# A change to a kernel

A Trainium2 kernel in raw Bass. Each change is traced through the code before it is run; then its result is given, and at the end why.

## The inputs

From the reference program:

~~~python
kernel_name = 'mk_vit_tower_d1_tok_img1024_r4_ebd50e'
~~~

The reference program's inputs, by name, type and shape:

~~~text
x: float32 [64, 3, 256, 256]
L0_tok_scharr: float32 [2, 1, 3, 3]
L0_attn_w: float32 [256]
L0_attn_u: float32 [256]
L0_attn_time_mix_k: float32 [1, 1, 256]
L0_attn_time_mix_v: float32 [1, 1, 256]
L0_attn_time_mix_r: float32 [1, 1, 256]
L0_attn_Wk: float32 [256, 256]
L0_attn_Wv: float32 [256, 256]
L0_attn_Wr: float32 [256, 256]
L0_attn_Wo: float32 [256, 256]
L0_ffn_Wg: float32 [8, 256]
L0_ffn_ln_scale: float32 [8, 256]
L0_ffn_ln_bias: float32 [8, 256]
L0_ffn_W1: float32 [8, 256, 64]
L0_ffn_b1: float32 [8, 64]
L0_ffn_W2: float32 [8, 64, 256]
L0_ffn_b2: float32 [8, 256]
~~~

## The kernel

This version passes the check below. Parts that the changes do not touch are left out, as marked.

~~~python
import concourse.bass as bass
from concourse import mybir
from contextlib import ExitStack
F32 = mybir.dt.float32
F32R = mybir.dt.float32r
BF16 = mybir.dt.bfloat16
ALU = mybir.AluOpType
ACT = mybir.ActivationFunctionType
AXIS_X = mybir.AxisListType.X
GRAY_WEIGHTS = (0.2989, 0.587, 0.114)
LN_EPS = 1e-5
NEVER = -1e38
BONUS_CAP = 40.0
MASK_OUT = -float(2 ** 40)
GRAY, EDGE, WKV, PROJ, FFN = range(5)
RESULTS_AHEAD = 2
UNROLL = 4
class Step:
    def __init__(self, j, u, pairs):
        self.j, self.u, self.pairs = j, u, pairs
    def has(self, stage):
        return not isinstance(self.j, int) or 0 <= UNROLL * self.j + self.u - stage < self.pairs
    def buf(self, stage, n=2):
        return (self.u - stage) % n
    def count(self, stage, per_pair, k, back=0):
        v = self.j * (UNROLL * per_pair) + (per_pair * (self.u - stage - back) + k)
        return min(max(0, v), per_pair * self.pairs) if isinstance(v, int) else v
    def dma_count(self, stage, dmas, n=2, back=0):
        v = self.j * (UNROLL // n * 16 * dmas) + 16 * dmas * ((self.u - stage - back) // n + 1)
        return max(0, v) if isinstance(v, int) else v
    def results(self, k, back=0):
        return RESULTS_AHEAD + self.count(FFN, 2, k, back)
def vision_layer(nc, x, scharr, w, u, time_mix_k, time_mix_v, time_mix_r, Wk, Wv, Wr, Wo,
                 Wg, ln_scale, ln_bias, W1, b1, W2, b2, out):
    B, NCOL, T, D = x.shape
    E, _, H = W1.shape
    P = 128
    PAIRS = B // 2
    HALF = T // P
    CH = D // P
    NB = HALF * 2
    NM = E * H // P
    assert T == 256 and D == 256 and NCOL == 3 and E == 8 and E * H == 512
    assert PAIRS % UNROLL == 0 and PAIRS // UNROLL >= 2
    ROW_W, ROW_U, ROW_TM = 0, 2, (4, 6, 8)
    ROW_SCALE, ROW_BIAS, ROW_B1 = 10, 10 + E * CH, 10 + 2 * E * CH
    ROWS = ROW_B1 + NM
    x_planes = x.rearrange("n c h w -> (n c) h w")
    gray_halo_dram = nc.dram_tensor("gray_halo_dram", [2, P, D + 2], F32).ap()
    with ExitStack() as ctx:
        def sb(name, shape, dt=F32):
            return ctx.enter_context(nc.sbuf_tensor(name, shape, dt))
        def sem(name):
            return ctx.enter_context(nc.semaphore(name))
# ... lines 55 to 59 left out
        edge = [sb(f"edge{i}", [P, NB, D]) for i in range(4)]
# ... lines 61 to 73 left out
        den = sb("den", [P, NB, T])
        abs_a = den[:, :, :].rearrange("p (h i) t -> p h (i t)", h=HALF)
        rwkv_hi, rwkv_lo = [sb(f"rwkv_{part}", [P, NB, T], F32R) for part in ("hi", "lo")]
# ... lines 77 to 91 left out
        best = sb("best", [P, NB])
        rank = sb("rank", [P, NB, E])
        best_rank = sb("best_rank", [P, NB])
        ident = sb("ident", [P, P])
# ... lines 96 to 98 left out
        band_halo = sb("band_halo", [P, 2 * HALF, P], F32R)
        params = sb("params", [P, ROWS])
        w_hi, w_lo = [[sb(f"w_{n}_{p}", [P, CH, D], F32R) for n in "kvro"] for p in ("hi", "lo")]
        wg_parts = sb("wg_parts", [P, CH, 2 * E], F32R)
        w1_hi, w1_lo = [sb(f"w1_{n}", [P, CH, E * H], F32R) for n in ("hi", "lo")]
        b1_full = sb("b1_full", [P, NM])
        w2_sb = sb("w2_sb", [P, NM, D])
        b2_parts = sb("b2_parts", [P, D], BF16)
        mask_rows = sb("mask_rows", [P, E * H], BF16)
        exp_w = sb("exp_w", [P, CH])
        neg_exp_w = sb("neg_exp_w", [P, CH])
        cap_less_u = sb("cap_less_u", [P, CH])
        cap = sb("cap", [P, 1])
        eps = sb("eps", [P, 2])
        descending = sb("descending", [P, E])
        scharr_all = sb("scharr_all", [P, 18])
        scharr_dj = sb("scharr_dj", [P, 6])
        scharr_hi = sb("scharr_hi", [P, 6], F32R)
        scharr_lo = sb("scharr_lo", [P, 6], F32R)
        w_raw = [(gate, bonus)[i // 2][:, 2 * (i % 2):2 * (i % 2) + 2, :] for i in range(4)]
        wg_raw = den[0:E, 0, :]
        params_raw = den[0:ROWS, 1, 0:P]
        b2_raw = den[:, 2, :]
        b2_rest = den[:, 3, :]
        b2_mid = den_state[:, 0, 0:128].bitcast(BF16)
        w1_raw = hidden[:, 0:2, :, :].rearrange("p a b c -> p a (b c)")
        halo_planes = v_sb[:, 0:3, :]
        halo_gray = v_sb[:, 3, :]
        halo_hi, halo_lo = [t[:, 0, :, :].rearrange("p i t -> p (i t)")[:, 0:D + 2]
                            for t in (normed2_hi, normed2_lo)]
        w1_scaled = resid[0][:, :, :].rearrange("p (a b) d -> p a (b d)", a=CH)
        shift = normed2[:, 0:3, 0:P]
        band = normed[:, 0:3, :].rearrange("p a (b m) -> p (a b) m", b=2)
        bank = [ctx.enter_context(nc.psum_tensor(f"bank{i}", [P, 512], F32)) for i in range(8)]
        logits_parts = bank[7][:, 0:NB * 2 * E].rearrange("p (b e) -> p b e", b=NB)
        route_ps = bank[2][:, 0:256].bitcast(BF16)
        BANK_EDGE, BANK_WO, BANK_K, BANK_V, BANK_R = (0, 1, 2, 3), (4, 5), (6, 7), (0, 1), (7, 0)
        BANK_HIDDEN, BANK_NORMED2, BANK_Y, BANK_NORMED = (3, 4, 5, 6), (1, 2), (3, 4), (5, 6)
        planes_in = [sem(f"planes_in{i}") for i in range(2)]
        s_params_in, s_scharr_in, s_scharr_dj_in = sem("params_in"), sem("scharr_in"), sem("scharr_dj_in")
        s_w_in, s_wg_in, s_w1_in, s_w2_in = sem("w_in"), sem("wg_in"), sem("w1_in"), sem("w2_in")
        s_b2_in, s_halo_planes_in = sem("b2_in"), sem("halo_planes_in")
        s_cleared, s_built = sem("cleared"), sem("built")
        s_dve_setup, s_act_setup, s_pe_setup = sem("dve_setup"), sem("act_setup"), sem("pe_setup")
        halo_in = sem("halo_in")
# ... lines 144 to 164 left out
        s_normed_i = (s_normed, s_normed2)
        s_logits_sum = sem("logits_sum")
        s_logits, s_best, s_hits, s_ranked, s_best_rank, s_route, s_route_ps, s_route_t = [sem(n) for n in (
            "logits", "best_done", "hits", "ranked", "best_rank_done", "route", "route_ps", "route_t")]
        s_hidden_ps, s_hidden, s_y_ps, s_result = [sem(n) for n in (
            "hidden_ps", "hidden_done", "y_ps", "result_done")]
        def run_steps(eng, step):
            for i in range(UNROLL):
                step(Step(0, i, PAIRS))
            with eng.Fori(1, PAIRS // UNROLL) as j:
                for i in range(UNROLL):
                    step(Step(j, i, PAIRS))
            for i in range(UNROLL):
                step(Step(PAIRS // UNROLL, i, PAIRS))
        block = ctx.enter_context(nc.Block())
        @block.sync
        def _(sp):
            def load_planes(j, c, buf):
                for half in range(HALF):
                    first = j * (UNROLL * 6) + 6 * c
                    src = x_planes[bass.ds(first, 6), half * P:(half + 1) * P, :]
                    sp.dma_start(planes[buf][:, 2 * half:2 * half + 2, :, :].rearrange("p i c w -> p (i c) w"),
                                 src.rearrange("n p w -> p n w")).then_inc(planes_in[buf], 16)
            sp.dma_start(scharr_all[:, :], scharr.rearrange("o i h w -> (o i h w)")
                         .partition_broadcast(P)).then_inc(s_scharr_in, 16)
            rows = [(ROW_W, w.rearrange("(r c) -> r c", c=P)), (ROW_U, u.rearrange("(r c) -> r c", c=P))]
            rows += [(r, t.rearrange("a b (r c) -> (a b r) c", c=P))
                     for r, t in zip(ROW_TM, (time_mix_k, time_mix_v, time_mix_r))]
            rows += [(ROW_SCALE, ln_scale.rearrange("e (r c) -> (e r) c", c=P)),
                     (ROW_BIAS, ln_bias.rearrange("e (r c) -> (e r) c", c=P)),
                     (ROW_B1, b1.rearrange("e h -> (e h)").rearrange("(r c) -> r c", c=P))]
            for r, src in rows:
                sp.dma_start(params_raw[r:r + src.shape[0], :], src).then_inc(s_params_in, 16)
            for i in range(3):
                sp.dma_start(halo_planes[:, i, :], x[:, i, P - 1:P + 1, :].rearrange("n r w -> n r w")
                             ).then_inc(s_halo_planes_in, 16)
            for i in range(3):
                sp.dma_start(scharr_dj[32 * i:32 * i + 3, :], scharr.rearrange("o i h w -> w (o i h)"),
                             allow_slow_non_contiguous=True).then_inc(s_scharr_dj_in, 16)
            for src, dst in zip((Wk, Wv, Wr, Wo), w_raw):
                sp.dma_start(dst, src.rearrange("(a p) c -> p a c", p=P)).then_inc(s_w_in, 16)
            sp.dma_start(w1_raw[:, 0, :].rearrange("p (e h) -> p e h", e=E),
                         W1[:, 0:P, :].rearrange("e p h -> p e h")).then_inc(s_w1_in, 16)
            sp.dma_start(w1_raw[:, 1, :].rearrange("p (e h) -> p e h", e=E),
                         W1[:, P:2 * P, :].rearrange("e p h -> p e h")).then_inc(s_w1_in, 16)
            sp.dma_start(wg_raw, Wg).then_inc(s_wg_in, 16)
            sp.wait_ge(s_cleared, 1)
            for i in range(3):
                sp.dma_start(b2_raw[32 * i:32 * i + E, :], b2).then_inc(s_b2_in, 16)
            sp.dma_start(w2_sb[:, :, :], W2.rearrange("e h d -> (e h) d").rearrange("(m p) d -> p m d", p=P)
                         ).then_inc(s_w2_in, 16)
            sp.wait_ge(s_cleared, 2)
            sp.wait_ge(s_dve_setup, 4)
            for i in range(4):
                part, rows = i // 2, slice(64 * (i % 2), 64 * (i % 2) + 64)
                sp.dma_start(gray_halo_dram[part, rows, :], (halo_hi, halo_lo)[part][rows, :].bitcast(F32)
                             ).then_inc(stored[i], 16)
            for i in range(4):
                sp.wait_ge(stored[i], 16)
            sp.wait_ge(s_built, 1)
            def step(at):
                if at.has(GRAY):
                    b = at.buf(GRAY)
                    sp.wait_ge(s_gray, at.count(GRAY, 1, 1, back=2))
                    load_planes(at.j, at.u, b)
                    sp.wait_ge(s_edge_ps, at.count(GRAY, 4, 4, back=1))
                    for i, part in enumerate((0, 0, 1)):
                        row = at.j * (UNROLL * 4) + 4 * at.u
                        src = bass.AP(gray_halo_dram.tensor, part * P * (D + 2) + row * (D + 2),
                                      [[1, 3], [D + 2, 4], [1, D]])
                        dst = halo[32 * i:32 * i + 3, :, :, :].bitcast(F32).rearrange("p i r w -> p (i r) w")
                        sp.dma_start(dst, src).then_inc(halo_in, 16)
                if at.has(FFN):
                    b = at.buf(FFN, 4)
                    for half in range(HALF):
                        sp.wait_ge(s_result, at.results(half + 1))
                        first = at.j * (UNROLL * 2) + 2 * (at.u - FFN)
                        dst = out[bass.ds(first, 2), half * P:(half + 1) * P, :].rearrange("n p w -> p n w")
                        sp.dma_start(dst, edge[b][:, 2 * half:2 * half + 2, :]).then_inc(stored[b], 16)
            run_steps(sp, step)
            for i in range(4):
                sp.wait_ge(stored[i], 16 + 16 * HALF * PAIRS // 4)
        @block.gpsimd
        def _(pool):
            pool.memset(b2_raw, 0.0).then_inc(s_cleared, 1)
            for t in (halo_hi, halo_lo):
                pool.memset(t[:, 0:1].bitcast(F32), 0.0)
                pool.memset(t[:, D + 1:D + 2].bitcast(F32), 0.0)
            pool.memset(shift, 0.0).then_inc(s_cleared, 1)
            pool.wait_ge(s_cleared, 2)
            for di in range(3):
                pool.affine_select(out=shift[:, di, :], in_=shift[:, di, :], compare_op=ALU.not_equal, fill=1.0,
                                   base=1 - di, pattern=[[-1, P]], channel_multiplier=1).then_inc(s_cleared, 1)
            pool.memset(mask_rows[:, :], MASK_OUT).then_inc(s_cleared, 1)
            pool.wait_ge(s_cleared, 6)
            pool.affine_select(out=mask_rows[:, :], in_=mask_rows[:, :], compare_op=ALU.is_ge, fill=0.0,
                               base=96 * H, pattern=[[1, E * H]], channel_multiplier=-H).then_inc(s_cleared, 1)
            pool.wait_ge(s_cleared, 7)
            pool.affine_select(out=mask_rows[:, :], in_=mask_rows[:, :], compare_op=ALU.is_ge, fill=0.0,
                               base=H - 1 - 96 * H, pattern=[[-1, E * H]], channel_multiplier=H).then_inc(s_cleared, 1)
            pool.memset(halo[:, :, :, :].bitcast(F32), 0.0)
            for g in (gray_hi, gray_lo):
                pool.memset(g[:, :, 0:1].bitcast(F32), 0.0)
                pool.memset(g[:, :, D + 1:D + 2].bitcast(F32), 0.0)
            pool.memset(normed_t[:, :, 0:1], 0.0)
            pool.memset(max_state[:, :, 0:1], NEVER)
            for t in (fresh, decay):
                pool.memset(t[:, :, 0:1], 0.0)
            for e in range(E):
                pool.memset(descending[:, e:e + 1], float(E - e))
            pool.memset(cap[:, :], BONUS_CAP)
            pool.memset(eps[:, 0:1], LN_EPS)
            pool.memset(eps[:, 1:2], LN_EPS * LN_EPS)
            pool.memset(band_halo[:, :, :].bitcast(F32), 0.0)
            pool.memset(b2_parts[:, :], 0.0)
            pool.memset(route[:, :, :], 0.0).then_inc(s_built, 1)
        @block.vector
        def _(dve):
            own = [0]
            def done(ins):
                own[0] += 1
                ins.then_inc(s_dve_setup, 1)
                dve.wait_ge(s_dve_setup, own[0])
            dve.wait_ge(s_halo_planes_in, 48)
            done(dve.tensor_scalar(halo_gray, halo_planes[:, 0, :], GRAY_WEIGHTS[0], None, ALU.mult))
            for i in (1, 2):
                done(dve.scalar_tensor_tensor(out=halo_gray, in0=halo_planes[:, i, :], scalar=GRAY_WEIGHTS[i],
                                              in1=halo_gray, op0=ALU.mult, op1=ALU.add))
            dve.wait_ge(s_act_setup, 1)
            done(dve.tensor_tensor(halo_lo[:, 1:D + 1], halo_gray, halo_hi[:, 1:D + 1].bitcast(F32), ALU.subtract))
            dve.wait_ge(s_scharr_in, 16)
            dve.wait_ge(s_scharr_dj_in, 48)
            dve.wait_ge(s_cleared, 5)
            done(dve.tensor_scalar(scharr_all[:, :], scharr_all[:, :], 0.5, None, ALU.mult))
            for i in range(3):
# ... lines 300 to 322 left out
            done(dve.tensor_tensor(band_lo[:, :, :], band, band_hi[:, :, :].bitcast(F32), ALU.subtract))
            dve.wait_ge(s_built, 1)
            for half, (col, di) in enumerate(((P - 1, 2), (0, 0))):
                for c in range(2):
                    for i, part in enumerate((scharr_hi, scharr_lo, scharr_hi)):
                        rows = slice(32 * i, 32 * i + 3)
                        dve.tensor_copy(band_halo[rows, 2 * half + c, col:col + 1],
                                        part[rows, 3 * c + di:3 * c + di + 1].bitcast(F32))
            dve.wait_ge(s_pe_setup, 1)
            done(dve.tensor_copy(params[:, :], bank[0][:, 0:ROWS]))
            dve.tensor_scalar(cap_less_u[:, :], params[:, ROW_U:ROW_U + CH], -1.0, BONUS_CAP, ALU.mult, ALU.add)
            dve.wait_ge(s_act_setup, 2)
            done(dve.tensor_scalar(neg_exp_w[:, :], exp_w[:, :], -1.0, None, ALU.mult))
            dve.wait_ge(s_w1_in, 32)
            for ct in range(CH):
                cols = params[:, ROW_SCALE + ct:ROW_BIAS:CH]
                done(dve.tensor_tensor(w1_scaled[:, ct, :].rearrange("p (e h) -> p e h", e=E),
                                       w1_raw[:, ct, :].rearrange("p (e h) -> p e h", e=E),
                                       cols.unsqueeze(2).to_broadcast([P, E, H]), ALU.mult))
            done(dve.tensor_copy(w1_hi[:, :, :], w1_scaled))
            done(dve.tensor_tensor(w1_lo[:, :, :], w1_scaled, w1_hi[:, :, :].bitcast(F32), ALU.subtract))
            dve.wait_ge(s_b2_in, 48)
            b2_high = b2_parts[:, :]
            done(dve.tensor_copy(b2_mid, b2_raw))
            done(dve.tensor_tensor(b2_rest, b2_raw, b2_mid, ALU.subtract))
            done(dve.tensor_copy(b2_high[0:E, :], b2_mid[0:E, :]))
            done(dve.tensor_copy(b2_mid, b2_rest))
            done(dve.tensor_copy(b2_high[32:32 + E, :], b2_mid[32:32 + E, :]))
            done(dve.tensor_tensor(b2_rest, b2_rest, b2_mid, ALU.subtract))
            done(dve.tensor_copy(b2_high[64:64 + E, :], b2_rest[64:64 + E, :]))
            dve.wait_ge(s_pe_setup, 3)
            for i in range(4):
                hi, lo = [t[i][:, :, :].rearrange("p a d -> p (a d)") for t in (w_hi, w_lo)]
                scale = 0.5 if i == 3 else 1.0
                done(dve.tensor_scalar(hi, bank[1 + i][:, :], scale, None, ALU.mult))
                dve.scalar_tensor_tensor(out=lo, in0=bank[1 + i][:, :], scalar=scale, in1=hi.bitcast(F32),
                                         op0=ALU.mult, op1=ALU.subtract)
            wg_t = bank[5][:, 0:CH * E].rearrange("p (c e) -> p c e", c=CH)
            done(dve.tensor_copy(wg_parts[:, :, 0:E], wg_t))
            dve.tensor_tensor(wg_parts[:, :, E:2 * E], wg_t, wg_parts[:, :, 0:E].bitcast(F32), ALU.subtract)
            dve.wait_ge(s_pe_setup, 4)
            for m in range(NM):
                for i in range(2):
                    rows = slice(64 * i, 64 * i + 64)
                    col = m * E + 2 * m + i
                    ins = dve.tensor_tensor(b1_full[rows, m:m + 1], bank[6][rows, col:col + 1],
                                            params[rows, ROW_B1 + m:ROW_B1 + m + 1], ALU.add)
            done(ins)
            dve.tensor_copy(best[:, 0:1], cap[:, :]).then_inc(s_result, RESULTS_AHEAD)
            def layer_norm_moments(i, src):
                for b in range(NB):
                    ins = dve.bn_stats(stats[i][:, b, :], src[:, b, :])
                ins.then_inc(s_stats[i], 1)
            def aggregate(i):
                for b in range(NB):
                    ins = dve.bn_aggr(moments[i][:, b, :], stats[i][:, b, :])
                ins.then_inc(s_moments[i], 1)
            def residual(half, at):
                dve.wait_ge(s_wo_ps, at.count(PROJ, 2, half + 1))
                dve.tensor_tensor(resid[at.buf(PROJ)][:, 2 * half:2 * half + 2, :], pair_view(bank[BANK_WO[half]]),
                                  edge[at.buf(PROJ, 4)][:, 2 * half:2 * half + 2, :], ALU.add
                                  ).then_inc(s_resid, 1)
            def edge_sum(half, at):
                dve.wait_ge(s_abs, at.count(EDGE, 4, 2 * half + 2))
                hh = edge[at.buf(EDGE, 4)][:, 2 * half:2 * half + 2, :].rearrange("p i w -> p (i w)")
                dve.tensor_tensor(hh, hh, abs_a[:, half, :], ALU.add).then_inc(s_edge, 1)
            def step(at):
                if at.has(FFN):
                    dve.wait_ge(s_logits, at.count(FFN, 1, 1))
                    dve.tensor_reduce(logits[:, :, :], logits_parts.rearrange("p b (n e) -> p b e n", n=2),
                                      AXIS_X, ALU.add).then_inc(s_logits_sum, 1)
                if at.has(EDGE):
                    edge_sum(0, at)
# ... lines 396 to 400 left out
                if at.has(WKV):
# ... lines 402 to 410 left out
                    for ct in range(CH):
                        dve.wait_ge(s_max, at.count(WKV, 2, 1 + ct))
                        dve.tensor_tensor(gap[:, 2 * ct:2 * ct + 2, :], pair_view(bank[BANK_K[ct]]),
                                          max_state[:, 2 * ct:2 * ct + 2, 0:T], ALU.subtract).then_inc(s_gap, 1)
                if at.has(EDGE):
                    dve.wait_ge(s_edge, at.count(EDGE, 2, 2))
                    layer_norm_moments(0, edge[at.buf(EDGE, 4)])
                if at.has(FFN):
                    dve.wait_ge(s_logits_sum, at.count(FFN, 1, 1))
                    dve.tensor_reduce(best[:, :], logits[:, :, :], AXIS_X, ALU.max).then_inc(s_best, 1)
                    dve.wait_ge(s_best, at.count(FFN, 1, 1))
                    dve.tensor_tensor(rank[:, :, :], logits[:, :, :],
# ... lines 423 to 503 left out
                if at.has(WKV):
                    dve.wait_ge(s_num, at.count(WKV, 1, 1))
                    dve.wait_ge(s_gate, at.count(WKV, 2, 2))
                    dve.scalar_tensor_tensor(out=bonus[:, :, :], in0=gate[:, :, :], scalar=1.0, in1=bonus[:, :, :],
                                             op0=ALU.add, op1=ALU.mult).then_inc(s_gated, 1)
                if at.has(GRAY):
                    dve.wait_ge(s_gray_hi, at.count(GRAY, 1, 1))
                    dve.tensor_tensor(gray_lo[:, :, 1:D + 1], gray[:, :, :], gray_hi[:, :, 1:D + 1].bitcast(F32),
                                      ALU.subtract).then_inc(s_gray_lo, 1)
                if at.has(FFN):
                    dve.wait_ge(s_resid, at.count(FFN, 2, 2))
                    for half in range(HALF):
                        dve.wait_ge(s_y_ps, at.count(FFN, 2, half + 1))
                        dve.tensor_tensor(edge[at.buf(FFN, 4)][:, 2 * half:2 * half + 2, :],
                                          pair_view(bank[BANK_Y[half]]), resid[at.buf(FFN)][:, 2 * half:2 * half + 2, :],
                                          ALU.add).then_inc(s_result, 1)
                if at.has(WKV):
                    dve.wait_ge(s_gated, at.count(WKV, 1, 1))
                    dve.wait_ge(s_recip, at.count(WKV, 1, 1))
                    dve.tensor_tensor(rwkv, bonus[:, :, :], den[:, :, :], ALU.mult).then_inc(s_rwkv, 1)
                if at.has(EDGE):
                    dve.wait_ge(s_normed_t, at.count(EDGE, 2, 2))
                    dve.tensor_tensor(step_diff[:, :, :], normed_t[:, :, 1:T + 1], normed_t[:, :, 0:T],
                                      ALU.subtract).then_inc(s_diff, 1)
                if at.has(WKV):
                    dve.wait_ge(s_rwkv_hi, at.count(WKV, 1, 1))
# ... lines 530 to 540 left out
            def mix(i, at):
                for ct in range(CH):
                    seg = slice(2 * ct, 2 * ct + 2)
                    ins = dve.scalar_tensor_tensor(
                        out=mixed[i][:, seg, :], in0=step_diff[:, seg, :],
                        scalar=params[:, ROW_TM[i] + ct:ROW_TM[i] + ct + 1],
                        in1=normed_t[:, seg, 0:T], op0=ALU.mult, op1=ALU.add)
                ins.then_inc(s_mixed, 1)
            def mixed_rest(i, stage, at):
                dve.wait_ge(s_mixed_hi, at.count(stage, 3, i + 1))
                dve.wait_ge(s_proj_ps, at.count(stage, 6, 2 * i + 2, back=1))
                dve.tensor_tensor(mixed_lo[i][:, :, :], mixed[i], mixed_hi[i][:, :, :].bitcast(F32), ALU.subtract
                                  ).then_inc(s_mixed_lo, 1)
            def flat(t):
                return t[:, :, :].rearrange("p s t -> p (s t)")
            def pair_view(ps):
                return ps[:, :].rearrange("p (i w) -> p i w", i=2)
            run_steps(dve, step)
        @block.scalar
        def _(act):
            act.wait_ge(s_dve_setup, 3)
            act.activation(halo_hi[:, 1:D + 1], halo_gray, ACT.Copy).then_inc(s_act_setup, 1)
            act.wait_ge(s_dve_setup, 13)
            act.activation(exp_w[:, :], params[:, ROW_W:ROW_W + CH], ACT.Exp).then_inc(s_act_setup, 1)
            def reciprocal_std(i, stage, at):
                act.wait_ge(s_moments[i], at.count(stage, 1, 1))
                act.activation(log_var[i][:, :], moments[i][:, :, 1], ACT.Ln, bias=eps[:, i:i + 1],
                               scale=1.0 if i == 0 else 1.0 + LN_EPS).then_inc(s_log_var[i], 1)
                act.wait_ge(s_log_var[i], at.count(stage, 1, 1))
                act.activation(rstd[i][:, :], log_var[i][:, :], ACT.Exp, scale=-0.5).then_inc(s_rstd[i], 1)
            def absolute(half, at):
                b = at.buf(EDGE, 4)
                act.wait_ge(s_rwkv, at.count(PROJ, 1, 1))
                act.wait_ge(stored[b], 16 + at.dma_count(FFN, 2, n=4, back=1))
                for c, dst in enumerate((abs_a[:, half, :], edge[b][:, 2 * half:2 * half + 2, :]
                                         .rearrange("p i w -> p (i w)"))):
                    act.wait_ge(s_edge_ps, at.count(EDGE, 4, 2 * half + c + 1))
                    act.activation(dst, bank[BANK_EDGE[2 * half + c]][:, :], ACT.Abs).then_inc(s_abs, 1)
            def step(at):
                if at.has(EDGE):
                    absolute(0, at)
# ... lines 582 to 593 left out
                if at.has(WKV):
# ... lines 595 to 609 left out
                    act.wait_ge(s_fresh_arg, at.count(WKV, 1, 1))
                    act.activation(fresh[:, :, 1:T + 1], fresh[:, :, 1:T + 1], ACT.Exp, scale=-1.0).then_inc(s_exps, 1)
                    act.wait_ge(s_decay_arg, at.count(WKV, 1, 1))
                    act.activation(decay[:, :, 1:T + 1], decay[:, :, 1:T + 1], ACT.Exp, scale=-1.0
# ... lines 614 to 632 left out
                if at.has(FFN):
                    for m in range(NM):
                        act.wait_ge(s_hidden_ps, at.count(FFN, 4, m + 1))
                        act.activation(hidden[:, m, :, :], pair_view(bank[BANK_HIDDEN[m]]), ACT.Gelu,
                                       bias=b1_full[:, m:m + 1]).then_inc(s_hidden, 1)
                if at.has(WKV):
                    act.wait_ge(s_mixed_lo, at.count(WKV, 3, 3))
# ... lines 640 to 660 left out
                if at.has(WKV):
                    act.preload_act_table_set("natural_log_exp_and_others")
                    act.wait_ge(s_den, at.count(WKV, 1, 1))
                    act.activation(den[:, :, :], den[:, :, :], ACT.Ln).then_inc(s_log_den, 1)
                    act.wait_ge(s_log_den, at.count(WKV, 1, 1))
                    act.activation(den[:, :, :], den[:, :, :], ACT.Exp, scale=-1.0).then_inc(s_recip, 1)
                if at.has(EDGE):
                    act.wait_ge(s_mixed, at.count(EDGE, 3, 3, back=1))
# ... lines 669 to 679 left out
            def mixed_high(i, stage, at):
                act.wait_ge(s_proj_ps, at.count(stage, 6, 2 * i + 2, back=1))
                act.wait_ge(s_mixed, at.count(stage, 3, i + 1))
                act.activation(mixed_hi[i][:, :, :], mixed[i], ACT.Copy).then_inc(s_mixed_hi, 1)
            def gate_of(ct, at):
                act.wait_ge(s_proj_ps, at.count(WKV, 6, 5 + ct))
                act.activation(gate[:, 2 * ct:2 * ct + 2, :], pair_view(bank[BANK_R[ct]]), ACT.Tanh, scale=0.5
                               ).then_inc(s_gate, 1)
            def copy_v(ct, at):
                act.wait_ge(s_proj_ps, at.count(WKV, 6, 3 + ct))
                act.activation(v_sb[:, 2 * ct:2 * ct + 2, :], pair_view(bank[BANK_V[ct]]), ACT.Copy
                               ).then_inc(s_v, 1)
            def pair_view(ps):
                return ps[:, :].rearrange("p (i w) -> p i w", i=2)
            act.wait_ge(s_dve_setup, SETUP_OPS)
            run_steps(act, step)
        @block.tensor
        def _(pe):
            pe.wait_ge(s_dve_setup, 6)
            pe.wait_ge(s_params_in, 16 * 8)
            pe.transpose(bank[0][:, 0:ROWS], params_raw, ident[0:ROWS, 0:ROWS]).then_inc(s_pe_setup, 1)
            pe.wait_ge(s_w_in, 64)
            for i in range(4):
                for ct in range(CH):
                    for dt in range(CH):
                        ins = pe.transpose(bank[1 + i][:, ct * D + dt * P:ct * D + (dt + 1) * P],
                                           w_raw[i][:, dt, ct * P:(ct + 1) * P], ident[:, :])
            ins.then_inc(s_pe_setup, 1)
            pe.wait_ge(s_wg_in, 16)
            for ct in range(CH):
                ins = pe.transpose(bank[5][:, ct * E:(ct + 1) * E], wg_raw[:, ct * P:(ct + 1) * P], ident[0:E, 0:E])
            ins.then_inc(s_pe_setup, 1)
            pe.wait_ge(s_w1_in, 32)
            pe.wait_ge(s_dve_setup, 13)
            for m in range(NM):
                for ct in range(CH):
                    ins = pe.matmul(bank[6][:, m * E:(m + 1) * E], w1_raw[:, ct, m * P:(m + 1) * P],
                                    params[:, ROW_BIAS + ct:ROW_B1:CH], start=(ct == 0), stop=(ct == CH - 1))
            ins.then_inc(s_pe_setup, 1)
            pe.wait_ge(s_w2_in, 16)
            pe.wait_ge(s_dve_setup, SETUP_OPS)
            pe.wait_ge(s_cleared, 8)
            def project(at, i, ct, dst):
                for kt in range(CH):
                    for n, (weights, part) in enumerate(((w_hi, mixed_hi), (w_lo, mixed_hi), (w_hi, mixed_lo))):
                        ins = pe.matmul(dst[:, :], weights[i][:, kt, ct * P:(ct + 1) * P],
                                        part[i][:, 2 * kt:2 * kt + 2, :].rearrange("p i t -> p (i t)"),
                                        start=(kt == 0 and n == 0), stop=(kt == CH - 1 and n == 2))
                ins.then_inc(s_proj_ps, 1)
            def step(at):
                if at.has(EDGE):
                    pe.wait_ge(s_gray_lo, at.count(EDGE, 1, 1))
                    pe.wait_ge(halo_in, at.count(EDGE, 48, 48))
                    for n in range(2 * HALF):
# ... lines 734 to 738 left out
                        else:
                            pe.wait_ge(s_result, at.results(1, back=1))
                        ps = bank[BANK_EDGE[n]]
                        for dj in range(3):
# ... lines 743 to 747 left out
                        pe.matmul(ps[:, :], band_halo[:, 2 * half + c, :], halo[:, :, 1 - half, :],
                                  start=False, stop=True).then_inc(s_edge_ps, 1)
                if at.has(WKV):
                    pe.wait_ge(s_mixed_lo, at.count(WKV, 3, 1))
# ... lines 752 to 761 left out
                if at.has(PROJ):
                    pe.wait_ge(s_rwkv_lo, at.count(PROJ, 1, 1))
                    pe.wait_ge(s_result, at.results(2, back=1))
                    output_projection(0, at)
                    pe.wait_ge(s_normed_t, at.count(EDGE, 2, 1, back=1))
                    output_projection(1, at)
                if at.has(FFN):
                    pe.wait_ge(s_normed2_lo, at.count(FFN, 2, 2))
                    for m in range(NM):
                        ps = bank[BANK_HIDDEN[m]]
                        if m == 0:
                            pe.wait_ge(s_abs, at.count(EDGE, 4, 4))
                            pe.wait_ge(s_result, at.results(1, back=1))
                        elif m < 3:
                            pe.wait_ge(s_resid, at.count(PROJ, 2, m))
# ... lines 777 to 794 left out
                        for n in ([], [0, 1], [2], [3])[m]:
                            pe.matmul(bank[BANK_HIDDEN[n]][:, :], mask_rows[:, n * P:(n + 1) * P],
                                      route_t[:, :, :].rearrange("p i t -> p (i t)"),
                                      start=False, stop=True).then_inc(s_hidden_ps, 1)
                if at.has(WKV):
                    pe.wait_ge(s_mixed_lo, at.count(WKV, 3, 3))
# ... lines 801 to 843 left out
            def transposed(src, n, ct):
                for i in range(2):
                    for half in range(HALF):
                        col = i * T + half * P
                        ins = pe.transpose(bank[n][:, col:col + P], src[:, 2 * half + i, ct * P:(ct + 1) * P],
                                           ident[:, :])
                return ins
            def output_projection(half, at):
                for i in range(2):
                    for kt in range(CH):
                        for n, (part, weights) in enumerate(((rwkv_hi, w_hi), (rwkv_hi, w_lo), (rwkv_lo, w_hi))):
                            ins = pe.matmul(bank[BANK_WO[half]][:, i * D:(i + 1) * D],
                                            part[:, 2 * kt + i, half * P:(half + 1) * P], weights[3][:, kt, :],
                                            start=(kt == 0 and n == 0), stop=(kt == CH - 1 and n == 2))
                ins.then_inc(s_wo_ps, 1)
            run_steps(pe, step)
SETUP_OPS = 31
_INS = ['x', 'L0_tok_scharr', 'L0_attn_w', 'L0_attn_u', 'L0_attn_time_mix_k', 'L0_attn_time_mix_v',
        'L0_attn_time_mix_r', 'L0_attn_Wk', 'L0_attn_Wv', 'L0_attn_Wr', 'L0_attn_Wo', 'L0_ffn_Wg',
        'L0_ffn_ln_scale', 'L0_ffn_ln_bias', 'L0_ffn_W1', 'L0_ffn_b1', 'L0_ffn_W2', 'L0_ffn_b2']
_OUTS = [((64, 256, 256), 'float32')]
def kernel(**inputs):
    import numpy as _np
# ... lines 867 to 871 left out
    for name in _INS:
        a = _np.ascontiguousarray(inputs[name])
        arrays[f"in_{name}_dram"] = a
        args.append(nc.dram_tensor(f"in_{name}_dram", a.shape, _mybir.dt.from_np(a.dtype), kind="ExternalInput").ap())
    for i, (shape, dtype) in enumerate(_OUTS):
        dt = _mybir.dt.from_np(_np.dtype(dtype))
        args.append(nc.dram_tensor(f"out_{i}_dram", shape, dt, kind="ExternalOutput").ap())
# ... lines 879 to 883 left out
~~~

## The check

Each version is built for the chip and then run in the instruction-level simulator with its race detector on. The run must end, and the outputs must be finite and agree with the reference within bounds. A version can fail by a data race, a semaphore race, a deadlock, NaN or inf, wrong values, a read of memory that it has not written, or a refusal by the build. The simulator fills memory that was never written with NaN and refuses most reads of bytes that still belong to an earlier tile.

## Change 1, to the kernel above

~~~diff
--- before.py
+++ after.py
@@ -18,6 +18,8 @@
 class Step:
     def __init__(self, j, u, pairs):
         self.j, self.u, self.pairs = j, u, pairs
+    def first(self):
+        return isinstance(self.j, int) and UNROLL * self.j + self.u == 0
     def has(self, stage):
         return not isinstance(self.j, int) or 0 <= UNROLL * self.j + self.u - stage < self.pairs
     def buf(self, stage, n=2):
@@ -116,10 +118,10 @@
         scharr_hi = sb("scharr_hi", [P, 6], F32R)
         scharr_lo = sb("scharr_lo", [P, 6], F32R)
         w_raw = [(gate, bonus)[i // 2][:, 2 * (i % 2):2 * (i % 2) + 2, :] for i in range(4)]
-        wg_raw = den[0:E, 0, :]
-        params_raw = den[0:ROWS, 1, 0:P]
-        b2_raw = den[:, 2, :]
-        b2_rest = den[:, 3, :]
+        wg_raw = edge[3][0:E, 0, :]
+        params_raw = edge[3][0:ROWS, 1, 0:P]
+        b2_raw = edge[3][:, 2, :]
+        b2_rest = edge[3][:, 3, :]
         b2_mid = den_state[:, 0, 0:128].bitcast(BF16)
         w1_raw = hidden[:, 0:2, :, :].rearrange("p a b c -> p a (b c)")
         halo_planes = v_sb[:, 0:3, :]
@@ -133,7 +135,12 @@
         logits_parts = bank[7][:, 0:NB * 2 * E].rearrange("p (b e) -> p b e", b=NB)
         route_ps = bank[2][:, 0:256].bitcast(BF16)
         BANK_EDGE, BANK_WO, BANK_K, BANK_V, BANK_R = (0, 1, 2, 3), (4, 5), (6, 7), (0, 1), (7, 0)
+        BANK_W = (5, 6, 4, 7)
         BANK_HIDDEN, BANK_NORMED2, BANK_Y, BANK_NORMED = (3, 4, 5, 6), (1, 2), (3, 4), (5, 6)
+        setup_bank = bank[0]
+        params_ps, wg_ps = setup_bank[:, 0:ROWS], setup_bank[:, 64:64 + CH * E]
+        b1_ps = setup_bank[:, 128:128 + NM * E]
+        assert ROWS <= 64
         planes_in = [sem(f"planes_in{i}") for i in range(2)]
         s_params_in, s_scharr_in, s_scharr_dj_in = sem("params_in"), sem("scharr_in"), sem("scharr_dj_in")
         s_w_in, s_wg_in, s_w1_in, s_w2_in = sem("w_in"), sem("wg_in"), sem("w1_in"), sem("w2_in")
@@ -168,9 +175,13 @@
             "logits", "best_done", "hits", "ranked", "best_rank_done", "route", "route_ps", "route_t")]
         s_hidden_ps, s_hidden, s_y_ps, s_result = [sem(n) for n in (
             "hidden_ps", "hidden_done", "y_ps", "result_done")]
-        def run_steps(eng, step):
+        def run_steps(eng, step, setup_before={}):
             for i in range(UNROLL):
+                if i in setup_before:
+                    setup_before[i]()
                 step(Step(0, i, PAIRS))
+            if UNROLL in setup_before:
+                setup_before[UNROLL]()
             with eng.Fori(1, PAIRS // UNROLL) as j:
                 for i in range(UNROLL):
                     step(Step(j, i, PAIRS))
@@ -185,30 +196,30 @@
                     src = x_planes[bass.ds(first, 6), half * P:(half + 1) * P, :]
                     sp.dma_start(planes[buf][:, 2 * half:2 * half + 2, :, :].rearrange("p i c w -> p (i c) w"),
                                  src.rearrange("n p w -> p n w")).then_inc(planes_in[buf], 16)
+            for i in range(3):
+                sp.dma_start(halo_planes[:, i, :], x[:, i, P - 1:P + 1, :].rearrange("n r w -> n r w")
+                             ).then_inc(s_halo_planes_in, 16)
             sp.dma_start(scharr_all[:, :], scharr.rearrange("o i h w -> (o i h w)")
                          .partition_broadcast(P)).then_inc(s_scharr_in, 16)
+            for i in range(3):
+                sp.dma_start(scharr_dj[32 * i:32 * i + 3, :], scharr.rearrange("o i h w -> w (o i h)"),
+                             allow_slow_non_contiguous=True).then_inc(s_scharr_dj_in, 16)
             rows = [(ROW_W, w.rearrange("(r c) -> r c", c=P)), (ROW_U, u.rearrange("(r c) -> r c", c=P))]
             rows += [(r, t.rearrange("a b (r c) -> (a b r) c", c=P))
                      for r, t in zip(ROW_TM, (time_mix_k, time_mix_v, time_mix_r))]
             rows += [(ROW_SCALE, ln_scale.rearrange("e (r c) -> (e r) c", c=P)),
                      (ROW_BIAS, ln_bias.rearrange("e (r c) -> (e r) c", c=P)),
                      (ROW_B1, b1.rearrange("e h -> (e h)").rearrange("(r c) -> r c", c=P))]
+            sp.wait_ge(s_cleared, 1)
             for r, src in rows:
                 sp.dma_start(params_raw[r:r + src.shape[0], :], src).then_inc(s_params_in, 16)
-            for i in range(3):
-                sp.dma_start(halo_planes[:, i, :], x[:, i, P - 1:P + 1, :].rearrange("n r w -> n r w")
-                             ).then_inc(s_halo_planes_in, 16)
-            for i in range(3):
-                sp.dma_start(scharr_dj[32 * i:32 * i + 3, :], scharr.rearrange("o i h w -> w (o i h)"),
-                             allow_slow_non_contiguous=True).then_inc(s_scharr_dj_in, 16)
+            load_planes(0, 0, 0)
+            sp.dma_start(wg_raw, Wg).then_inc(s_wg_in, 16)
+            for ct in range(CH):
+                sp.dma_start(w1_raw[:, ct, :].rearrange("p (e h) -> p e h", e=E),
+                             W1[:, ct * P:(ct + 1) * P, :].rearrange("e p h -> p e h")).then_inc(s_w1_in, 16)
             for src, dst in zip((Wk, Wv, Wr, Wo), w_raw):
                 sp.dma_start(dst, src.rearrange("(a p) c -> p a c", p=P)).then_inc(s_w_in, 16)
-            sp.dma_start(w1_raw[:, 0, :].rearrange("p (e h) -> p e h", e=E),
-                         W1[:, 0:P, :].rearrange("e p h -> p e h")).then_inc(s_w1_in, 16)
-            sp.dma_start(w1_raw[:, 1, :].rearrange("p (e h) -> p e h", e=E),
-                         W1[:, P:2 * P, :].rearrange("e p h -> p e h")).then_inc(s_w1_in, 16)
-            sp.dma_start(wg_raw, Wg).then_inc(s_wg_in, 16)
-            sp.wait_ge(s_cleared, 1)
             for i in range(3):
                 sp.dma_start(b2_raw[32 * i:32 * i + E, :], b2).then_inc(s_b2_in, 16)
             sp.dma_start(w2_sb[:, :, :], W2.rearrange("e h d -> (e h) d").rearrange("(m p) d -> p m d", p=P)
@@ -226,7 +237,8 @@
                 if at.has(GRAY):
                     b = at.buf(GRAY)
                     sp.wait_ge(s_gray, at.count(GRAY, 1, 1, back=2))
-                    load_planes(at.j, at.u, b)
+                    if not at.first():
+                        load_planes(at.j, at.u, b)
                     sp.wait_ge(s_edge_ps, at.count(GRAY, 4, 4, back=1))
                     for i, part in enumerate((0, 0, 1)):
                         row = at.j * (UNROLL * 4) + 4 * at.u
@@ -326,49 +338,57 @@
                 for c in range(2):
                     for i, part in enumerate((scharr_hi, scharr_lo, scharr_hi)):
                         rows = slice(32 * i, 32 * i + 3)
-                        dve.tensor_copy(band_halo[rows, 2 * half + c, col:col + 1],
-                                        part[rows, 3 * c + di:3 * c + di + 1].bitcast(F32))
+                        ins = dve.tensor_copy(band_halo[rows, 2 * half + c, col:col + 1],
+                                              part[rows, 3 * c + di:3 * c + di + 1].bitcast(F32))
+            done(ins)
             dve.wait_ge(s_pe_setup, 1)
-            done(dve.tensor_copy(params[:, :], bank[0][:, 0:ROWS]))
-            dve.tensor_scalar(cap_less_u[:, :], params[:, ROW_U:ROW_U + CH], -1.0, BONUS_CAP, ALU.mult, ALU.add)
-            dve.wait_ge(s_act_setup, 2)
-            done(dve.tensor_scalar(neg_exp_w[:, :], exp_w[:, :], -1.0, None, ALU.mult))
-            dve.wait_ge(s_w1_in, 32)
-            for ct in range(CH):
-                cols = params[:, ROW_SCALE + ct:ROW_BIAS:CH]
-                done(dve.tensor_tensor(w1_scaled[:, ct, :].rearrange("p (e h) -> p e h", e=E),
-                                       w1_raw[:, ct, :].rearrange("p (e h) -> p e h", e=E),
-                                       cols.unsqueeze(2).to_broadcast([P, E, H]), ALU.mult))
-            done(dve.tensor_copy(w1_hi[:, :, :], w1_scaled))
-            done(dve.tensor_tensor(w1_lo[:, :, :], w1_scaled, w1_hi[:, :, :].bitcast(F32), ALU.subtract))
-            dve.wait_ge(s_b2_in, 48)
-            b2_high = b2_parts[:, :]
-            done(dve.tensor_copy(b2_mid, b2_raw))
-            done(dve.tensor_tensor(b2_rest, b2_raw, b2_mid, ALU.subtract))
-            done(dve.tensor_copy(b2_high[0:E, :], b2_mid[0:E, :]))
-            done(dve.tensor_copy(b2_mid, b2_rest))
-            done(dve.tensor_copy(b2_high[32:32 + E, :], b2_mid[32:32 + E, :]))
-            done(dve.tensor_tensor(b2_rest, b2_rest, b2_mid, ALU.subtract))
-            done(dve.tensor_copy(b2_high[64:64 + E, :], b2_rest[64:64 + E, :]))
-            dve.wait_ge(s_pe_setup, 3)
-            for i in range(4):
-                hi, lo = [t[i][:, :, :].rearrange("p a d -> p (a d)") for t in (w_hi, w_lo)]
-                scale = 0.5 if i == 3 else 1.0
-                done(dve.tensor_scalar(hi, bank[1 + i][:, :], scale, None, ALU.mult))
-                dve.scalar_tensor_tensor(out=lo, in0=bank[1 + i][:, :], scalar=scale, in1=hi.bitcast(F32),
-                                         op0=ALU.mult, op1=ALU.subtract)
-            wg_t = bank[5][:, 0:CH * E].rearrange("p (c e) -> p c e", c=CH)
+            done(dve.tensor_copy(params[:, :], params_ps))
+            dve.wait_ge(s_pe_setup, 2)
+            wg_t = wg_ps.rearrange("p (c e) -> p c e", c=CH)
             done(dve.tensor_copy(wg_parts[:, :, 0:E], wg_t))
             dve.tensor_tensor(wg_parts[:, :, E:2 * E], wg_t, wg_parts[:, :, 0:E].bitcast(F32), ALU.subtract)
-            dve.wait_ge(s_pe_setup, 4)
+            dve.wait_ge(s_pe_setup, 3)
             for m in range(NM):
                 for i in range(2):
                     rows = slice(64 * i, 64 * i + 64)
                     col = m * E + 2 * m + i
-                    ins = dve.tensor_tensor(b1_full[rows, m:m + 1], bank[6][rows, col:col + 1],
+                    ins = dve.tensor_tensor(b1_full[rows, m:m + 1], b1_ps[rows, col:col + 1],
                                             params[rows, ROW_B1 + m:ROW_B1 + m + 1], ALU.add)
             done(ins)
-            dve.tensor_copy(best[:, 0:1], cap[:, :]).then_inc(s_result, RESULTS_AHEAD)
+            assert own[0] == SETUP_CONV
+            def setup_projections():
+                dve.tensor_copy(best[:, 0:1], cap[:, :]).then_inc(s_result, RESULTS_AHEAD)
+                dve.tensor_scalar(cap_less_u[:, :], params[:, ROW_U:ROW_U + CH], -1.0, BONUS_CAP,
+                                  ALU.mult, ALU.add)
+                dve.wait_ge(s_act_setup, 2)
+                done(dve.tensor_scalar(neg_exp_w[:, :], exp_w[:, :], -1.0, None, ALU.mult))
+                dve.wait_ge(s_pe_setup, 4)
+                for i in range(4):
+                    hi, lo = [t[i][:, :, :].rearrange("p a d -> p (a d)") for t in (w_hi, w_lo)]
+                    scale = 0.5 if i == 3 else 1.0
+                    done(dve.tensor_scalar(hi, bank[BANK_W[i]][:, :], scale, None, ALU.mult))
+                    ins = dve.scalar_tensor_tensor(out=lo, in0=bank[BANK_W[i]][:, :], scalar=scale,
+                                                   in1=hi.bitcast(F32), op0=ALU.mult, op1=ALU.subtract)
+                done(ins)
+                assert own[0] == SETUP_PROJECTIONS
+            def setup_experts():
+                for ct in range(CH):
+                    cols = params[:, ROW_SCALE + ct:ROW_BIAS:CH]
+                    done(dve.tensor_tensor(w1_scaled[:, ct, :].rearrange("p (e h) -> p e h", e=E),
+                                           w1_raw[:, ct, :].rearrange("p (e h) -> p e h", e=E),
+                                           cols.unsqueeze(2).to_broadcast([P, E, H]), ALU.mult))
+                done(dve.tensor_copy(w1_hi[:, :, :], w1_scaled))
+                done(dve.tensor_tensor(w1_lo[:, :, :], w1_scaled, w1_hi[:, :, :].bitcast(F32), ALU.subtract))
+                dve.wait_ge(s_b2_in, 48)
+                b2_high = b2_parts[:, :]
+                done(dve.tensor_copy(b2_mid, b2_raw))
+                done(dve.tensor_tensor(b2_rest, b2_raw, b2_mid, ALU.subtract))
+                done(dve.tensor_copy(b2_high[0:E, :], b2_mid[0:E, :]))
+                done(dve.tensor_copy(b2_mid, b2_rest))
+                done(dve.tensor_copy(b2_high[32:32 + E, :], b2_mid[32:32 + E, :]))
+                done(dve.tensor_tensor(b2_rest, b2_rest, b2_mid, ALU.subtract))
+                done(dve.tensor_copy(b2_high[64:64 + E, :], b2_rest[64:64 + E, :]))
+                assert own[0] == SETUP_ALL
             def layer_norm_moments(i, src):
                 for b in range(NB):
                     ins = dve.bn_stats(stats[i][:, b, :], src[:, b, :])
@@ -555,12 +575,12 @@
                 return t[:, :, :].rearrange("p s t -> p (s t)")
             def pair_view(ps):
                 return ps[:, :].rearrange("p (i w) -> p i w", i=2)
-            run_steps(dve, step)
+            run_steps(dve, step, {1: setup_projections, 2: setup_experts})
         @block.scalar
         def _(act):
             act.wait_ge(s_dve_setup, 3)
             act.activation(halo_hi[:, 1:D + 1], halo_gray, ACT.Copy).then_inc(s_act_setup, 1)
-            act.wait_ge(s_dve_setup, 13)
+            act.wait_ge(s_dve_setup, SETUP_PARAMS)
             act.activation(exp_w[:, :], params[:, ROW_W:ROW_W + CH], ACT.Exp).then_inc(s_act_setup, 1)
             def reciprocal_std(i, stage, at):
                 act.wait_ge(s_moments[i], at.count(stage, 1, 1))
@@ -691,34 +711,36 @@
                                ).then_inc(s_v, 1)
             def pair_view(ps):
                 return ps[:, :].rearrange("p (i w) -> p i w", i=2)
-            act.wait_ge(s_dve_setup, SETUP_OPS)
-            run_steps(act, step)
+            act.wait_ge(s_dve_setup, SETUP_CONV)
+            run_steps(act, step, {2: lambda: act.wait_ge(s_dve_setup, SETUP_PROJECTIONS)})
         @block.tensor
         def _(pe):
-            pe.wait_ge(s_dve_setup, 6)
+            pe.wait_ge(s_dve_setup, SETUP_IDENT)
             pe.wait_ge(s_params_in, 16 * 8)
-            pe.transpose(bank[0][:, 0:ROWS], params_raw, ident[0:ROWS, 0:ROWS]).then_inc(s_pe_setup, 1)
+            pe.transpose(params_ps, params_raw, ident[0:ROWS, 0:ROWS]).then_inc(s_pe_setup, 1)
+            pe.wait_ge(s_wg_in, 16)
+            for ct in range(CH):
+                ins = pe.transpose(wg_ps[:, ct * E:(ct + 1) * E], wg_raw[:, ct * P:(ct + 1) * P], ident[0:E, 0:E])
+            ins.then_inc(s_pe_setup, 1)
+            pe.wait_ge(s_w1_in, 32)
+            pe.wait_ge(s_dve_setup, SETUP_PARAMS)
+            for m in range(NM):
+                for ct in range(CH):
+                    ins = pe.matmul(b1_ps[:, m * E:(m + 1) * E], w1_raw[:, ct, m * P:(m + 1) * P],
+                                    params[:, ROW_BIAS + ct:ROW_B1:CH], start=(ct == 0), stop=(ct == CH - 1))
+            ins.then_inc(s_pe_setup, 1)
             pe.wait_ge(s_w_in, 64)
             for i in range(4):
                 for ct in range(CH):
                     for dt in range(CH):
-                        ins = pe.transpose(bank[1 + i][:, ct * D + dt * P:ct * D + (dt + 1) * P],
+                        ins = pe.transpose(bank[BANK_W[i]][:, ct * D + dt * P:ct * D + (dt + 1) * P],
                                            w_raw[i][:, dt, ct * P:(ct + 1) * P], ident[:, :])
             ins.then_inc(s_pe_setup, 1)
-            pe.wait_ge(s_wg_in, 16)
-            for ct in range(CH):
-                ins = pe.transpose(bank[5][:, ct * E:(ct + 1) * E], wg_raw[:, ct * P:(ct + 1) * P], ident[0:E, 0:E])
-            ins.then_inc(s_pe_setup, 1)
-            pe.wait_ge(s_w1_in, 32)
-            pe.wait_ge(s_dve_setup, 13)
-            for m in range(NM):
-                for ct in range(CH):
-                    ins = pe.matmul(bank[6][:, m * E:(m + 1) * E], w1_raw[:, ct, m * P:(m + 1) * P],
-                                    params[:, ROW_BIAS + ct:ROW_B1:CH], start=(ct == 0), stop=(ct == CH - 1))
-            ins.then_inc(s_pe_setup, 1)
-            pe.wait_ge(s_w2_in, 16)
-            pe.wait_ge(s_dve_setup, SETUP_OPS)
-            pe.wait_ge(s_cleared, 8)
+            pe.wait_ge(s_dve_setup, SETUP_CONV)
+            def before_experts():
+                pe.wait_ge(s_w2_in, 16)
+                pe.wait_ge(s_dve_setup, SETUP_ALL)
+                pe.wait_ge(s_cleared, 8)
             def project(at, i, ct, dst):
                 for kt in range(CH):
                     for n, (weights, part) in enumerate(((w_hi, mixed_hi), (w_lo, mixed_hi), (w_hi, mixed_lo))):
@@ -856,8 +878,8 @@
                                             part[:, 2 * kt + i, half * P:(half + 1) * P], weights[3][:, kt, :],
                                             start=(kt == 0 and n == 0), stop=(kt == CH - 1 and n == 2))
                 ins.then_inc(s_wo_ps, 1)
-            run_steps(pe, step)
-SETUP_OPS = 31
+            run_steps(pe, step, {2: lambda: pe.wait_ge(s_dve_setup, SETUP_PROJECTIONS), UNROLL: before_experts})
+SETUP_IDENT, SETUP_PARAMS, SETUP_CONV, SETUP_PROJECTIONS, SETUP_ALL = 6, 14, 16, 22, 33
 _INS = ['x', 'L0_tok_scharr', 'L0_attn_w', 'L0_attn_u', 'L0_attn_time_mix_k', 'L0_attn_time_mix_v',
         'L0_attn_time_mix_r', 'L0_attn_Wk', 'L0_attn_Wv', 'L0_attn_Wr', 'L0_attn_Wo', 'L0_ffn_Wg',
         'L0_ffn_ln_scale', 'L0_ffn_ln_bias', 'L0_ffn_W1', 'L0_ffn_b1', 'L0_ffn_W2', 'L0_ffn_b2']
~~~

### Trace

1. Hunks in order.
- `Step.first()` is added.
- `wg_raw`, `params_raw`, `b2_raw`, `b2_rest` move from `den` to `edge[3]`.
- `BANK_W = (5, 6, 4, 7)` is added. `params_ps`, `wg_ps` and `b1_ps` become columns 0:46, 64:80 and 128:160 of bank 0.
- `run_steps` takes `setup_before`.
- The SP loads are reordered; `s_cleared` is awaited before the params, and planes of pair 0 load early.
- The SP step skips that load when `first()`.
- DVE setup splits into three parts; `done(ins)` is added after the band_halo copies.
- ACT and PE wait on new `s_dve_setup` counts, and PE setup is reordered.
- The constants become 6, 14, 16, 22, 33.

2. Do the counts agree? The old params copy made count 13; one new `done` precedes it, so it now makes 14 = `SETUP_PARAMS`. The wg copy makes 15 and b1 makes 16 = `SETUP_CONV`. In `setup_projections`, `neg_exp_w` makes 17, four `hi` make 21, and the last `done(ins)` makes 22. In `setup_experts`, two scalings, hi and lo, and seven b2 operations are 11, giving 33. All asserts hold. `SETUP_IDENT` stays 6, since nothing before it in DVE changed.

3. Can anything wait for ever? PE issues its four setup groups before its steps. It needs `SETUP_PARAMS` for b1, and DVE gives that after `s_pe_setup` 1. DVE reaches 16 with `s_pe_setup` 3; PE then does the w transposes (4) and waits for 16. In step 1, PE EDGE waits `s_result >= at.results(1, back=1)`, which is 2 + max(0, negative) = 2. DVE posts `RESULTS_AHEAD` at the head of `setup_projections`, before its step 1 and without needing PE's step 1. `s_act_setup` 2 follows count 14. `before_experts` runs before the Fori, whose first trip (u = 0, j = 1) is the first with FFN; DVE reaches 33 before its step 2. The chain has no cycle in printed lines.

4. Is `edge[3]` free long enough? EDGE uses `buf(EDGE, 4) = (u - 1) % 4`, so steps 1, 2, 3 use edge 0, 1, 2 and step 4 uses edge 3. At step 4 `absolute` waits `s_rwkv >= at.count(PROJ, 1, 1)` = 2, an increment DVE makes in step 3, after `setup_experts`. The last use of `b2_rest` is thus ordered before ACT writes. The new buffer is also why `abs_a`, a view of `den`, may be written in step 1 while b2 is still staged.

5. Were removed waits needed? `dve.wait_ge(s_w1_in, 32)` is gone. DVE passed `s_pe_setup` 3 before `setup_experts`, and PE reached that after `pe.wait_ge(s_w1_in, 32)`, so w1 has landed. `w1_raw` lives in `hidden`; ACT writes `hidden` only after `s_hidden_ps`, which PE posts after `SETUP_ALL`. `w1_scaled` is `resid[0]`, first needed by PROJ in step 3, on DVE itself. `b2_mid` is in `den_state`; its WKV lines are left out, but WKV starts at step 2, after the experts part.

6. `w_raw` lies in `gate` and `bonus`. ACT writes `gate` at WKV in step 2, after `SETUP_PROJECTIONS`; DVE had `s_pe_setup` 4 before that. Banks 4 to 7 are read by `setup_projections` while PE step 1 writes EDGE into banks 0 to 3, so these do not meet. PE writes `BANK_NORMED` (5, 6) from data that depends on DVE's moments in step 1, later than those reads; the intermediate lines are partly left out.

7. The early plane load: `load_planes(0, 0, 0)` writes planes[0] with integer j, and `first()` skips only j = 0, u = 0. Each plane buffer still gets two DMAs per use, so `planes_in` counts are unchanged. The allocation of `planes` is left out; none of the printed setup views names it.

8. Does sharing bank 0 keep PE and DVE apart? Before, params, wg and b1 had banks 0, 5 and 6. Now PE runs `pe.transpose(params_ps, ...)` with increment 1, then waits only `s_wg_in >= 16` and transposes into `wg_ps`. DVE, on `s_pe_setup` 1, runs `done(dve.tensor_copy(params[:, :], params_ps))`. No line makes PE wait for that copy before writing columns 64:80. So a PE write and a DVE read of one bank, in all four quadrants, are unordered.

9. Next pair: after `s_dve_setup` 14, PE writes `b1_ps` in bank 0. The same event releases DVE to read `wg_t`, given `s_pe_setup` 2. DVE issues two reads, `tensor_copy(wg_parts[:, :, 0:E], wg_t)` and the subtract. PE's only other gate is `s_w1_in` 32. Count 15, which would mark the first wg copy finished, is not awaited by PE before these matmuls. If w1 has already landed, both engines start on one signal, so real overlap in time is plausible.

10. Do disjoint columns close it? The bytes do not overlap: 0:46, 64:80 and 128:160. The Trainium skill's PSUM page says that two engines on one bank and 32-partition quadrant collide even at different addresses, raise `PSUM_COLLISION`, and hand the reader wrong data; it asks for guarding by bank and quadrant. All three tiles span 128 partitions on output, so no quadrant is spared.

11. Accumulation in the shared bank: each b1 group begins with `start=(ct == 0)`, finishes before the next m begins, and clears only bits. Data of `wg_ps` stays, and the sums are right. The b1 read after `s_pe_setup` 3 is safe: PE's next writes go to banks 5, 6, 4, 7, and EDGE into bank 0 follows `SETUP_CONV`.

12. Weighing: counts, staging and waits close. The standing fault is bank 0 in steps 8 and 9, where PE writes and DVE reads lack an order. It would be met in setup, ahead of anything else. The uncertainty is whether the check treats disjoint columns of one bank as a conflict, or needs them to overlap in simulated time. Forecast: a PSUM bank conflict reported as a data race.

Verdict before the run: it fails with a data race (chance of passing: 39 in 100).

### Result

The version failed with a data race.

~~~text
PsumBankConflict: PSUM bank conflict (core 0): DVE READ(bank0) and the earlier PE WRITE(bank0) both use PSUM bank 0, partitions 0-31, and nothing orders them: the earlier instruction is PE instruction #3 and engine DVE is only synchronized with PE instructions through #1.
Prior Instruction I-2579 :  PE Matmult out=[dt.float32@bank0_set+72:[[512, 128], [1, 8]]] in=[dt.float32@ident_set:[[128, 8], [1, 8]], dt.float32@edge3_set+128:[[1024, 8], [1, 128]]] start_tensor_calc=True stop_tensor_calc=True is_transpose=True tile_size=(32, 128) tile_position=(0, 0)  update:S[pe_setup]++1
Current Instruction I-445 : DVE TensorCopy wait:S[pe_setup]>=1 out=[dt.float32@params_set:[[46, 128], [1, 46]]] in=[dt.float32@bank0_set:[[512, 128], [1, 46]]]  update:S[dve_setup]++1
~~~

## Trying a fix

Step 8 found it: PE #3, I-2579, writes bank0+72 (the second `wg_ps` transpose), while DVE's params copy I-445 is ordered only behind PE #1. A repair needs one bank per product; that also removes step 9's pair, without new waits.

~~~diff
--- before.py
+++ after.py
@@ -138,8 +138,6 @@
         BANK_W = (5, 6, 4, 7)
         BANK_HIDDEN, BANK_NORMED2, BANK_Y, BANK_NORMED = (3, 4, 5, 6), (1, 2), (3, 4), (5, 6)
-        setup_bank = bank[0]
-        params_ps, wg_ps = setup_bank[:, 0:ROWS], setup_bank[:, 64:64 + CH * E]
-        b1_ps = setup_bank[:, 128:128 + NM * E]
-        assert ROWS <= 64
+        params_ps, wg_ps = bank[0][:, 0:ROWS], bank[1][:, 0:CH * E]
+        b1_ps = bank[2][:, 0:NM * E]
         planes_in = [sem(f"planes_in{i}") for i in range(2)]
         s_params_in, s_scharr_in, s_scharr_dj_in = sem("params_in"), sem("scharr_in"), sem("scharr_dj_in")
~~~

Params, wg and b1 now occupy banks 0, 1 and 2, and the weight transposes stay in 5, 6, 4 and 7, so setup writes and reads no longer share a bank. PE rewrites banks 0 to 3 only after `SETUP_CONV`, which follows all three reads. No count changes. The remaining risk is a fault hidden so far: an alias of `planes`, `hidden`, `gate` or `den_state` in left-out lines. That risk is moderate. Chance of passing: 80 in 100.

The patched version passed the check.

The run confirms the cause: with one bank per product the conflict is gone, and no second fault shows; the patched version was not run on a chip. This cures the fault without a new wait. It gives up the single setup bank, taking banks 1 and 2 during setup as well. The try's word "needs" is too strong: separate banks are one repair, and another is to keep bank 0 and have PE wait for DVE's reads of it, the subtract's included, before its next writes to it. The forecast's alias risks were guesses at left-out lines.

## Why change 1 failed

The deciding rule, from the Trainium skill's PSUM page, is that a TensorE write and a VectorE read must be kept apart by bank and 32-partition quadrant, not by address. Before the change the three products lay in banks 0, 5 and 6, so these lines needed no order between them. On a chip the page measures such an overlap as `PSUM_COLLISION` with wrong read data; whether the two overlap in time here was not run.

The trace in hindsight. Step 8 decided it, and step 10 gives the rule that disjoint columns do not help. Steps 2 and 3 hold: the counts 14, 16, 22 and 33 agree, and nothing waits for ever. The doubt in step 12, whether disjoint columns in one bank count as a conflict, is settled: they do. Step 9's second pair, the b1 matmuls against the wg reads, has no order in the printed lines either, though the message does not name it; the patched version removes it too, with `wg_ps` in bank 1 and `b1_ps` in bank 2. Steps 5, 6 and 7 rest partly on left-out lines (WKV, EDGE and the `planes` allocation).

To carry over. When a change packs PSUM results of several PE groups into one bank, check that each PE write and each access by another engine to the same bank and quadrant are ordered, one way or the other, whatever the columns.
